# A change to a kernel

A Trainium2 kernel in raw Bass. Each change is traced through the code before it is run; then its result is given, and at the end why.

## The inputs

From the reference program:

~~~python
kernel_name = 'mk_hybrid_d2_jaxref_r8_4ea434'
~~~

The reference program's inputs, by name, type and shape:

~~~text
L0_attn_a_x: float32 [2, 1024, 128]
L0_attn_a_qkv_w: float32 [384, 128]
L0_attn_a_qkv_b: float32 [384]
L0_attn_a_out_w: float32 [128, 128]
L0_attn_a_out_b: float32 [128]
L0_attn_b_W_in: float32 [256, 128]
L0_attn_b_b_in: float32 [256]
L0_attn_b_W_s: float32 [128, 128]
L0_attn_b_b_s: float32 [128]
L0_attn_b_W_o: float32 [128, 128]
L0_attn_b_b_o: float32 [128]
L0_ffn_w_gate: int32 [384, 128]
L0_ffn_w_up: int32 [384, 128]
L0_ffn_w_down: int32 [128, 384]
L1_attn_a_W_q: float32 [128, 128]
L1_attn_a_W_k: float32 [128, 128]
L1_attn_a_W_v: float32 [128, 128]
L1_attn_a_W_o: float32 [128, 128]
L1_attn_a_W_down_kv: float32 [128, 32]
L1_attn_a_W_up_k: float32 [32, 128]
L1_attn_a_W_up_v: float32 [32, 128]
L1_attn_b_in_proj_w: float32 [560, 128]
L1_attn_b_conv_w: float32 [128, 1, 4]
L1_attn_b_conv_b: float32 [128]
L1_attn_b_out_proj_w: float32 [128, 144]
L1_attn_b_ln_g: float32 [128]
L1_attn_b_ln_b: float32 [128]
L1_attn_b_gn_g: float32 [128]
L1_attn_b_gn_b: float32 [128]
L1_attn_b_A_log: float32 [128, 16]
L1_attn_b_D: float32 [128]
L1_ffn_w1_w: float32 [512, 128]
L1_ffn_w1_s: float32 [512]
L1_ffn_w2_w: float32 [512, 128]
L1_ffn_w2_s: float32 [512]
L1_ffn_h1_w: float32 [512, 512]
L1_ffn_h1_s: float32 [512]
L1_ffn_h2_w: float32 [512, 512]
L1_ffn_h2_s: float32 [512]
L1_ffn_w3_w: float32 [128, 512]
L1_ffn_w3_s: float32 [128]
~~~

## The kernel

This version passes the check below. Parts that the changes do not touch are left out, as marked.

~~~python
from contextlib import ExitStack
import numpy as np
import concourse.bass as bass
from concourse import mybir
F32 = mybir.dt.float32
BF16 = mybir.dt.bfloat16
I32 = mybir.dt.int32
U8 = mybir.dt.uint8
ALU = mybir.AluOpType
ACT = mybir.ActivationFunctionType
AX_X = mybir.AxisListType.X
P = 128
B, S = 2, 1024
TOK = B * S
CH = 512
NCH = TOK // CH
H, HD = 16, 8
GH = 4
# ... lines 19 to 24 stand in the diff
HID0, HID1 = 384, 512
NJ0, NJ1 = HID0 // P, HID1 // P
QSCALE = 1.0 / 127.0
DS, KW = 16, 4
NKT = S // P
LAMBDA = 0.01
KP = 48
MROWS = 2
NGRP = B * NG
NEG = -1.0e30
def win_start(t):
    return min(max(QT * t - WIN, 0), CH - P)
def win_queries(t):
    return QT * t, min(QT * (t + 1), CH)
def shape_constants():
    p = np.arange(P)
    f = np.float32
    same = lambda w: (p[:, None] // w == p[None, :] // w).astype(f)
# ... lines 43 to 56 stand in the diff
        for a in range(NG):
# ... lines 58 to 64 stand in the diff
        ok = np.abs(win_start(t) + p[:, None] - np.arange(q0, q1)[None, :]) <= WIN
        m[:, q0:q1][ok] = 1
    c["window"] = m
    oh = np.zeros((P, DS // 4, 32), f)
    for i in range(DS // 4):
        oh[:, i, i] = 1.0 / P
    c["statecol"] = oh.reshape(P, -1)
    tri = np.zeros((P, 2 * DS), f)
# ... lines 73 to 76 left out
    for half in range(2):
# ... lines 78 to 88 left out
def build(nc, W, out):
    ctx = ExitStack()
    with ctx:
        def sb(name, shape, dt=F32):
            return ctx.enter_context(nc.sbuf_tensor(name, shape, dt))
        sems = {}
        def sem(name):
            if name not in sems:
                sems[name] = ctx.enter_context(nc.semaphore(name))
            return sems[name]
        PS = ctx.enter_context(nc.psum_tensor("PS", [P, 8, CH], F32))
        XP = sb("XP", [P, TOK])
        XR = sb("XR", [P, TOK])
        XN = sb("XN", [P, TOK])
        SQ = sb("SQ", [P, NCH, CH])
        loads = []
        ARENA = 124 * 1024
# ... lines 106 to 112 stand in the diff
            else:
                t = sb("w_" + name, [P, width], dt)
            loads.append((t, name))
            return t
        center, mean, ident = load("center", P), load("mean", P), load("ident", P)
        N_FIRST = len(loads)
# ... lines 119 to 129 stand in the diff
        wsT, bs_ = load("wsT", P), load("bs", 1)
        woT, bo_ = load("woT", P), load("bob", 1)
        N_EARLY = len(loads)
        w1T, w2T = load("w1T", HID1), load("w2T", HID1)
        h1T, h2T = load("h1T", NJ1 * HID1), load("h2T", NJ1 * HID1)
        w3T = load("w3T", HID1)
        scl = load("scl", 4 * NJ1 + 1)
        wqkv1, wlow = load("wqkv1", 3 * P), load("wlow", 3 * P)
        wo1 = load("wo1", NG * P)
        fixT = load("fixT", GH * P)
        minT = load("minT", 6 * P)
# ... lines 141 to 151 stand in the diff
            if at is None:
                at = arena_at[0]
                arena_at[0] += size
            assert at + size <= ARENA, (at, size)
            v = arena[:, at:at + size].bitcast(dt)
            if len(free) == 2:
                v = v.rearrange("p (a b) -> p a b", a=free[0])
            if len(free) == 3:
                v = v.rearrange("p (a b c) -> p a b c", a=free[0], b=free[1])
            if len(free) == 4:
                v = v.rearrange("p (a b c d) -> p a b c d", a=free[0], b=free[1], c=free[2])
            return v
        def chunk(c, n=CH):
            return bass.ts(c, n)
# ... lines 166 to 169 left out
        x_ready = sem("x_ready")
        x_in, w_first, w_a0, w_in, w_late = (sem(n) for n in ("x_in", "w_first", "w_a0", "w_in", "w_late"))
        consts_ready, ffn0_ready = sem("consts_ready"), sem("ffn0_ready")
        load_parts = ((w_first, 0, N_FIRST), (w_a0, N_FIRST, N_A0), (w_in, N_A0, N_EARLY), (w_late, N_EARLY, len(loads)))
        def wait_loads(eng, part):
            s, n0, n1 = load_parts[part]
            eng.wait_ge(s, 16 * (n1 - n0))
        def apart(eng):
# ... lines 178 to 184 stand in the diff
        ln_affine, ln_free = sem("ln_affine"), sem("ln_free")
        minus_half = sb("minus_half", [P, 2 * NW])
        VAR = sb("VAR", [P, 2, 2, 2 * NW])
        def spread_column(t, out_, column):
            return t.transpose(out_, column.broadcast_to((P, P)), ident[:])
        def ln_count(k, c):
            return 1 + NCH * k + c + 1
        def ln_at(bank):
            return NW * (bank % 2)
        def ln_pe(t, k, stage, src=None):
            src = src if src is not None else XP if stage < 2 else XR
            for c, bank in enumerate(LN_BANKS[k]):
                if src is XN:
                    t.wait_ge(ln_free, ln_count(k - 1, c))
                elif stage > 0:
                    t.wait_ge(x_ready, 2 + NCH * (stage - 1) + (c // 2 * 2 + 1 if stage == 2 else c))
# ... lines 201 to 209 left out
            for c, bank in enumerate(LN_BANKS[k]):
                t.wait_ge(ln_inverse, 2 * k + c // 2 + 1)
                for w in range(NW):
                    at = ln_at(bank) + w
                    mm = spread_column(t, PS[:, bank, w * P:(w + 1) * P], VAR[:, 1, c // 2, at:at + 1])
                mm.then_inc(ln_spread, 1)
        def ln_act(a, k, dst=None):
            for c, bank in enumerate(LN_BANKS[k]):
                a.wait_ge(ln_centered, NCH * k + c + 1)
                nc.scalar.activation(SQ[:, c, :], PS[:, bank, :], ACT.Square).then_inc(ln_squared, 1)
        def ln_pool(g, k):
            for half in range(2):
                g.wait_ge(ln_moved, 2 * k + half + 1)
                if half == 1:
                    g.wait_ge(ln_inverse, 2 * k + 1)
                nc.gpsimd.tensor_tensor(VAR[:, 1, half, :], VAR[:, 0, half, :], minus_half[:], ALU.pow
                                        ).then_inc(ln_inverse, 1)
        def ln_dve(v, k, dst=None, affine=None):
            dst = XN if dst is None else dst
            def move(half):
                v.wait_ge(ln_var, NCH * k + 2 * half + 2)
                b0 = min(LN_BANKS[k][2 * half:2 * half + 2])
                v.tensor_scalar(VAR[:, 0, half, :].rearrange("p (b w) -> p b w", b=2), PS[:, b0:b0 + 2, 0:NW], EPS, None,
                                ALU.add).then_inc(ln_moved, 1)
# ... lines 234 to 239 left out
            for c, bank in enumerate(LN_BANKS[k]):
# ... lines 241 to 243 left out
                if affine is None:
                    v.tensor_tensor(d, d, PS[:, bank, :], ALU.mult).then_inc(ln_free, 1)
                else:
                    v.scalar_tensor_tensor(out=d, in0=d, scalar=affine[0], in1=PS[:, bank, :],
                                           op0=ALU.mult, op1=ALU.mult).then_inc(ln_affine, 1)
                    v.wait_ge(ln_affine, c + 1)
                    v.tensor_scalar(d, d, affine[1], None, ALU.add).then_inc(ln_free, 1)
        RSUM = sb("RSUM", [P, 1, P])
        def sums_pe(t, bank, src, done):
            for a in range(NG):
                for w in range(NW):
                    mm = t.matmul(PS[32 * w:32 * w + 32, bank, 0:P], pick[:, 32 * a:32 * a + 32], src(a)[:, w * P:(w + 1) * P],
                                  start=(a == 0), stop=(a == NG - 1), skip_group_check=True)
            mm.then_inc(done, 1)
        def spread_sums_pe(t, bank, a, rsum, done):
            for w in range(NW):
                for g in range(GH):
                    row = 32 * w + GH * a + g
                    mm = t.matmul(PS[32 * g:32 * g + 32, bank, w * P:(w + 1) * P],
                                  ident[:, row:row + 1].broadcast_to((P, 32)), rsum, start=True, stop=True,
# ... lines 264 to 494 stand in the diff
        def f0_pe(t, use, k):
            def up(c, j):
                t.wait_ge(ln_free, ln_count(k, 0) + c)
                for b in range(NJ0):
                    m = NJ0 * NCH * use + NJ0 * c + b
                    r = (NJ0 * j + b) % 2
                    t.wait_ge(f0_h_free, m + 1)
# ... lines 502 to 505 left out
            def down(c, j):
                t.wait_ge(f0_h_free, 2 + NJ0 * NCH * use + NJ0 * c + NJ0)
                if j == 0:
                    t.wait_ge(ln_free, ln_count(k, NCH - 1))
                stage = (1, 3)[use]
                t.wait_ge(x_ready, 1 + NCH * stage + c)
# ... lines 512 to 520 left out
        def f0_act(a, use):
            def body(c, j):
                for b in range(NJ0):
# ... lines 524 to 526 left out
                    a.wait_ge(f0_h_free, m + 1)
                    nc.scalar.activation(F0_SG[:, r, :], PS[:, r, :], ACT.Silu).then_inc(f0_silu, 1)
            pairs(a, body)
        def f0_dve(v, use, natural):
            def up(c, j):
                for b in range(NJ0):
# ... lines 533 to 535 left out
                    v.tensor_tensor(F0_H[:, j, b, :], F0_SG[:, r, :], PS[:, 2 + r, :], ALU.mult).then_inc(f0_h_free, 1)
            def down(c, j):
                v.wait_ge(f0_y, NCH * use + c + 1)
                if natural:
                    dst = XR[:, bass.ds((c - j) * CH, S)].rearrange("p (a two) -> p a two", two=2)[:, :, j]
                    v.tensor_tensor(dst, PS[:, 4, :], XP[:, chunk(c)], ALU.add).then_inc(x_ready, 1)
                else:
                    v.tensor_tensor(XR[:, chunk(c)], PS[:, 4, :], XR[:, chunk(c)], ALU.add).then_inc(x_ready, 1)
# ... lines 544 to 548 left out
        arena_at[0] = 0
        XV, GT, SV, SA = (place([NCH, CH]) for _ in range(4))
        assert arena_at[0] <= PK_AT
        arena_at[0] = PK_AT + PK_SIZE
        SBB, HS, XS = (place([NCH, CH]) for _ in range(3))
        b0_gv, b0_gate, b0_val, b0_s, b0_sv = sem("b0_gv"), sem("b0_gate"), sem("b0_val"), sem("b0_s"), sem("b0_sv")
        b0_a, b0_b, b0_h, b0_y, b0_t = sem("b0_a"), sem("b0_b"), sem("b0_h"), sem("b0_y"), sem("b0_t")
        def b0_pe(t, k):
            for c in range(NCH + 3):
                if c < NCH:
                    t.wait_ge(ln_free, ln_count(k, c if c < 2 else NCH - 1))
# ... lines 560 to 568 left out
        def b0_act(a):
            for c in range(NCH + 1):
                if c < NCH:
                    a.wait_ge(b0_gv, c + 1)
                    nc.scalar.activation(GT[:, c, :], PS[:, 2 * c, :], ACT.Sigmoid, bias=bin_[:, 0:1]).then_inc(b0_gate, 1)
                if c >= 1:
                    a.wait_ge(b0_s, c)
                    nc.scalar.activation(SV[:, c - 1, :], PS[:, 2 * c - 1, :], ACT.Tanh, bias=bs_[:, 0:1]).then_inc(b0_sv, 1)
        def b0_dve(v):
            def scan(c):
                v.wait_ge(b0_gate, c + 1)
                v.tensor_scalar(SA[:, c, :], GT[:, c, :], -1.0, 1.0, ALU.mult, ALU.add).then_inc(b0_a, 1)
                v.wait_ge(b0_sv, c + 1)
                v.tensor_tensor(SBB[:, c, :], GT[:, c, :], SV[:, c, :], ALU.mult).then_inc(b0_b, 1)
# ... lines 583 to 588 left out
            def residual(c):
                x = slice(c * CH, (c + 1) * CH)
                v.wait_ge(b0_y, c + 1)
                v.scalar_tensor_tensor(out=XS[:, c, :], in0=PS[:, c, :], scalar=bo_[:, 0:1], in1=XN[:, x],
                                       op0=ALU.add, op1=ALU.add).then_inc(b0_t, 1)
                v.wait_ge(b0_t, c + 1)
                v.tensor_tensor(XR[:, x], XR[:, x], XS[:, c, :], ALU.add).then_inc(x_ready, 1)
# ... lines 596 to 603 left out
        arena_at[0] = 0
# ... lines 605 to 607 left out
        PK = place([NSLOT, 2, 4, S], BF16)
# ... lines 609 to 611 left out
        arena_at[0] = 0
# ... lines 613 to 722 left out
        def a1_minus_ones(g):
            g.wait_ge(x_ready, 1 + NCH)
            g.wait_ge(ln_inverse, 2 * 2)
            for i, r in enumerate((32, 96)):
                rows = PK[r:r + KP + MROWS - 32, :, 1, :, :].rearrange("p n a t -> p n (a t)")
# ... lines 728 to 789 left out
        def unit_dve(v, u):
# ... lines 791 to 793 left out
            at = S - P - q * P
# ... lines 795 to 806 left out
        def maxima_dve(v, m):
# ... lines 808 to 810 left out
            rows = slice(0, 2 * NT1)
# ... lines 812 to 861 left out
        def pv_pe(t, T):
# ... lines 863 to 869 left out
            for m, (a_, b_, q) in enumerate(layout(T)[3]):
                for g in range(GH):
                    mm = t.matmul(PS[32 * g:32 * g + 32, O_BANK, q:q + b_ - a_], VG[:, n % 2, kt, g, :],
                                  PT[:, T % 2, g, a_:b_], start=(s % NKT == 0 and m == 0), stop=(s % NKT == NKT - 1),
                                  skip_group_check=True)
            mm.then_inc(pv_free, 1)
        def exp_act(a, T, i):
            e = GH * T + i
            a0_, a1_ = layout(T)[1]
# ... lines 879 to 881 left out
        def diag_exp_act(a, T):
            at = layout(T)[2]
# ... lines 884 to 916 left out
        def last_norm_dve(v, c):
            v.wait_ge(a1_bc, c - 1)
            v.tensor_tensor(output(c, LAST), output(c, LAST), PS[:, A1_SPREAD[c], :], ALU.mult).then_inc(a1_inv, 1)
        def a1_residual_dve(v, c):
            v.wait_ge(a1_y, c + 1)
            x = XR[:, c * CH:(c + 1) * CH]
            v.tensor_tensor(x, PS[:, A1_OUT[c], :], x, ALU.add).then_inc(x_ready, 1)
# ... lines 924 to 929 left out
        def a1_pe(t):
# ... lines 931 to 940 left out
            for T in range(NSTEP):
# ... lines 942 to 976 left out
                if T == LN5_AT:
                    t.wait_ge(x_ready, 1 + NCH * 4 + 2)
# ... lines 979 to 1004 left out
                    half_out(a, n - 1, 1)
                if is_diag(T):
                    diag_exp_act(a, T)
            half_out(a, NGRP - 1, 1)
        def a1_dve(v):
            a1_prep_dve(v)
            v.wait_ge(a1_lo_free, 8 + 4 * (NCH - 1))
            v.memset(SQ[:, 0, 0:3 * P], 0.0).then_inc(preload, 1)
            v.wait_ge(preload, 3)
            for u in range(LEAD):
                unit_dve(v, u)
                if u == NT1 - 1:
                    both_sides_dve(v, 0)
                if u == NT1 + 1:
                    maxima_dve(v, 0)
            for T in range(NSTEP):
                n, s = divmod(T, NS)
# ... lines 1022 to 1032 left out
                if s == RECIPROCAL_AT and n > 0:
                    v.wait_ge(den_in, 16 * n)
                    v.reciprocal(RS, RS).then_inc(den_r, 1)
# ... lines 1036 to 1052 left out
        def a1_sp(sp):
            sp.wait_ge(x_ready, 1 + NCH * 4)
# ... lines 1055 to 1062 left out
            def packs(n):
                for g in (1, 0, 3, 2):
                    for side, orders in ((0, ((0, 3, 0), (1, 2, 3), (2, 1, 5))), (2, ((None, 3, 0), (None, 2, 3), (None, 1, 5)))):
                        for piece, reps, at in orders:
                            rows = slice(row0(g) + at * HD, row0(g) + (at + reps) * HD)
# ... lines 1068 to 1074 left out
            def maxima(n):
                sp.wait_ge(m_l, n + 1)
                for half in range(2):
                    for k in range(2):
                        row = 64 * half + KP + k
                        dst = PK[row:row + 1, n % NSLOT, 0, :, :].rearrange("p a (t q) -> p (a t) q", q=P)
                        sp.dma_start(dst, MH[NT1 * half:NT1 * half + NT1, n % 2, k, :]).then_inc(pk_m, 16)
            def denominators(n):
                sp.wait_ge(o_free, 2 * n + 2)
                for g in range(GH):
                    sp.dma_start(dscr[n, g:g + 1, :], ON[32 * g + HD:32 * g + HD + 1, n, :]).then_inc(den_out, 16)
# ... lines 1086 to 1089 left out
            def reciprocals(n):
# ... lines 1091 to 1095 left out
                for g in range(GH):
                    sp.dma_start(RB[32 * g:32 * g + HD, :], rscr[n, g:g + 1, :].broadcast_to((HD, S))).then_inc(rec_in, 16)
# ... lines 1098 to 1123 left out
        arena_at[0] = 0
# ... lines 1125 to 1164 left out
        def spread_pe(t, pos, b, bank):
            t.wait_ge(ln_inverse, 10 + pos + 1)
            for j in range(2):
                for w in range(NW):
                    at = NW * j + w
# ... lines 1170 to 1187 left out
        def scale_dve(v, pos, b, bank, dst, affine=None):
# ... lines 1189 to 1199 left out
        def f1_pe(t, p, k0, k1):
            b = p % 2
            for k in range(k0, k1):
# ... lines 1203 to 1216 left out
                elif k < 40:
                    q, half = divmod(k - 8, 2)
# ... lines 1219 to 1229 left out
                else:
                    j, half = divmod(k - 40, 2)
# ... lines 1232 to 1238 left out
        def f1_act(a, p, k0, k1):
            for k in range(k0, k1):
                if k < 8:
# ... lines 1242 to 1245 left out
                    nc.scalar.activation(F1_SG[:, r, :], PS[:, 2 * r, :], ACT.Silu,
                                         scale=scl[:, S_W1 + blk:S_W1 + blk + 1]).then_inc(f1_silu, 1)
                elif k < 40 and k % 2 == 1:
# ... lines 1249 to 1252 left out
                    nc.scalar.activation(F1_H[F1_OUT[layer][j]][:, blk, :], PS[:, blk, :], ACT.Gelu,
                                         scale=scl[:, s0 + blk:s0 + blk + 1]).then_inc(f1_g, 1)
# ... lines 1255 to 1305 left out
        def m_evict_dve(v, c, bank0):
            j, at = c % 2, chunk(c)
# ... lines 1308 to 1737 left out
        PRELOADS = ((a1_lo_free, 8), (a1_v, 1))
        out_done = sem("out_done")
        preload = sem("preload")
        block = ctx.enter_context(nc.Block())
        @block.sync
        def _(sp):
            sp.dma_start(XP[:], W["xT"]).then_inc(x_in, 16)
            for done, n0, n1 in load_parts:
                for t, name in loads[n0:n1]:
                    sp.dma_start(t if name in early_at else t[:], W[name]).then_inc(done, 16)
            a1_sp(sp)
            for c in range(NCH):
                sp.wait_ge(x_f1, NCH + c + 1)
                sp.dma_start(out[:, chunk(c)], XR[:, chunk(c)]).then_inc(out_done, 16)
            sp.wait_ge(out_done, 16 * NCH)
        @block.tensor
        def _(t):
            t.wait_ge(x_in, 16)
# ... lines 1756 to 1762 stand in the diff
            f0_pe(t, 0, 1)
            ln_pe(t, 2, 2)
            wait_loads(t, 2)
            b0_pe(t, 2)
            ln_pe(t, 3, 3)
# ... lines 1768 to 1772 left out
        def _(a):
# ... lines 1774 to 1781 left out
            b0_act(a)
            ln_act(a, 3)
            f0_act(a, 1)
            ln_act(a, 4)
            a1_act(a)
# ... lines 1787 to 1802 stand in the diff
            v.tensor_scalar(ffn0[:], ffn0i, QSCALE, None, ALU.mult).then_inc(ffn0_ready, 1)
            a0_dve(v)
            ln_dve(v, 1)
            f0_dve(v, 0, True)
            ln_dve(v, 2)
# ... lines 1808 to 1814 left out
        def _(g):
            g.wait_ge(consts_ready, 1)
            for k in range(5):
# ... lines 1818 to 1822 left out
                if k == 3:
                    g.wait_ge(ln_inverse, 2 * 4)
                    a1_ones(g)
            a1_pool(g)
            late_pool(g)
def pad_heads(w):
    n = w.shape[1]
    r = np.zeros((P, NG, n), w.dtype)
# ... lines 1831 to 1836 stand in the diff
    i = {k: np.asarray(v) for k, v in inputs.items()}
    col = lambda a: a.reshape(-1, 1)
    w = shape_constants()
    w["xT"] = i["L0_attn_a_x"].reshape(B, S // 2, 2, P).transpose(3, 0, 2, 1).reshape(P, TOK)
# ... lines 1841 to 1847 stand in the diff
    w["wsT"], w["bs"] = i["L0_attn_b_W_s"].T, col(i["L0_attn_b_b_s"])
    w["woT"], w["bob"] = i["L0_attn_b_W_o"].T, col(i["L0_attn_b_b_o"])
    rows = lambda a: a.T.reshape(NJ1, P, -1).transpose(1, 0, 2).reshape(P, -1)
    w["w1T"], w["w2T"] = i["L1_ffn_w1_w"].T, i["L1_ffn_w2_w"].T
    w["h1T"], w["h2T"], w["w3T"] = rows(i["L1_ffn_h1_w"]), rows(i["L1_ffn_h2_w"]), rows(i["L1_ffn_w3_w"])
    w["scl"] = np.concatenate([i[f"L1_ffn_{n}_s"].reshape(-1, P).T for n in ("w1", "w2", "h1", "h2", "w3")], 1)
    w["wqkv1"] = np.concatenate([i[f"L1_attn_a_W_{n}"] for n in "qkv"], 1)
# ... lines 1855 to 1883 left out
~~~

## The check

Each version is built for the chip and then run in the instruction-level simulator with its race detector on. The run must end, and the outputs must be finite and agree with the reference within bounds. A version can fail by a data race, a semaphore race, a deadlock, NaN or inf, wrong values, a read of memory that it has not written, or a refusal by the build. The simulator fills memory that was never written with NaN and refuses most reads of bytes that still belong to an earlier tile. The race detector takes semaphore waits and drains, with what follows from them, as order. Queue order serves between TensorE's matmuls and transposes, except in the row-tile case below; on another engine it does not order a compute instruction's write after an earlier compute instruction's read, whatever the distance. It also counts as data races, when nothing orders them, two engines on one PSUM bank and 32-partition quadrant, reads included; two matmuls from different row tiles of one tiling mode into one bank and quadrant; and two Pool instructions in which different Q7 cores both read or both write the same 16 partitions, the cores being counted from each operand's start partition. A wait on an engine's compute instruction covers its earlier compute instructions. Most reads of SBUF or PSUM bytes last written under another tensor's name are refused, padding included.

## Change 1, to the kernel above

~~~diff
--- before.py
+++ after.py
@@ -19,6 +19,7 @@
 NG = H // GH
 EPS = 1e-5
 NORM_EPS = 1e-6
+TINY = 1e-37
 WIN = 8
 QT = P - 2 * WIN
 NT0 = -(-CH // QT)
@@ -43,14 +44,8 @@
     c = {}
     c["center"] = (np.eye(P) - 1.0 / P).astype(f)
     c["mean"] = np.full((P, P), 1.0 / P, f)
-    rows = np.zeros((2, P, 2 * H), f)
-    for n in range(2):
-        rows[n, :, n * H:(n + 1) * H] = p[:, None] // HD == np.arange(H)[None, :]
-    c["normrows"] = rows.transpose(1, 0, 2).reshape(P, -1)
-    back = np.zeros((CH // P, 2, P, P), f)
-    for w in range(CH // P):
-        back[w, :, 32 * w:32 * w + 32] = rows.transpose(0, 2, 1)
-    c["normback"] = back.transpose(2, 0, 1, 3).reshape(P, -1)
+    c["headsum"] = same(HD)
+    c["quad"] = (p[:, None] // HD % GH == np.arange(GH)[None, :]).astype(f)
     c["groupmean"] = same(P // 8) / 16
     pick = np.zeros((P, NG, 2, NG, GH), f)
     for g in range(GH):
@@ -58,7 +53,6 @@
             pick[32 * g + HD, a, :, a, g] = 1
     c["pick"] = pick.reshape(P, NG * 32)
     c["ident"] = np.eye(P, dtype=f)
-    c["headmask"] = (p[:, None] // HD == np.arange(H)[None, :]).astype(f)
     m = np.zeros((P, CH), f)
     for t in range(NT0):
         q0, q1 = win_queries(t)
@@ -106,7 +100,6 @@
         PK_AT, PK_SIZE = NGRP * S * 4, 2 * GH * 4 * S * 2
         arena = sb("arena", [P, ARENA], U8)
         early_at = {"ffn0i": ARENA - 4 * 3 * HID0, "window": ARENA - 4 * (3 * HID0 + CH)}
-        early_at["normback"] = early_at["window"] - 4 * 2 * CH
         def load(name, width, dt=F32):
             if name in early_at:
                 t = arena[:, early_at[name]:early_at[name] + 4 * width].bitcast(dt)
@@ -119,11 +112,9 @@
         qkvT = load("qkvT", 3 * P)
         bqk = load("bqk", 2)
         bvrow = load("bvrow", P)
-        normrows, headmask = load("normrows", 4 * H), load("headmask", H)
-        pick = load("pick", NG * 32)
-        normback = load("normback", 2 * CH)
+        headsum, quad = load("headsum", P), load("quad", GH)
         windowf = load("window", CH)
-        wo0, bo0 = load("wo0", NG * P), load("bo0", 1)
+        wo0, bo0 = load("wo0", GH * P), load("bo0", 1)
         N_A0 = len(loads)
         ffn0i = load("ffn0i", 3 * HID0, I32)
         winb, bin_ = load("winb", 2 * P), load("binb", 2)
@@ -141,11 +132,12 @@
         mout = load("mout", 2 * P)
         mvec = load("mvec", 2 + KW + 1 + 2 + 1 + DS)
         groupmean, statecol = load("groupmean", P), load("statecol", (DS // 4) * 32)
-        negrow = load("negrow", P)
+        negrow, pick = load("negrow", P), load("pick", NG * 32)
         tri = load("tri", 2 * DS)
         negb, trib = sb("negb", [P, P], BF16), sb("trib", [P, 2 * DS], BF16)
         ffn0 = sb("ffn0", [P, 3 * HID0])
         tiny = sb("tiny", [P, 32])
+        ones, eps = sb("ones", [P, 32]), sb("eps", [P, 2])
         arena_at = [0]
         def place(free, dt=F32, at=None):
             size = int(np.prod(free)) * (2 if dt == BF16 else 4)
@@ -178,7 +170,8 @@
             eng.sem_inc(passed[eng.engine], 1)
         passed = {nc.scalar.engine: sem("passed_act"), nc.vector.engine: sem("passed_dve")}
         NW = CH // P
-        LN_BANKS = {k: (4, 5, 6, 7) for k in (0, 1, 3, 7, 8)}
+        LN_BANKS = {k: (4, 5, 6, 7) for k in (0, 3, 7, 8)}
+        LN_BANKS[1] = (4, 5, 7, 6)
         LN_BANKS.update({2: (6, 7, 5, 4), 4: (6, 7, 5, 4), 5: (6, 7, 4, 5), 6: (2, 3, 6, 7)})
         ln_centered, ln_squared, ln_copied, ln_var = sem("ln_centered"), sem("ln_squared"), sem("ln_copied"), sem("ln_var")
         ln_moved, ln_inverse, ln_spread = sem("ln_moved"), sem("ln_inverse"), sem("ln_spread")
@@ -264,231 +257,251 @@
                                   skip_group_check=True)
             mm.then_inc(done, 1)
         arena_at[0] = 0
-        NKZ = 2 * GH
-        Q0, K0 = place([NCH, CH]), place([NCH, CH])
-        QS, KS = place([CH]), place([CH])
-        NRM = place([2, P])
-        VC = place([NCH, NT0, P])
-        VW = [place([NT0, H, 32]) for _ in range(2)]
-        KZ = place([NKZ, CH])
-        E0 = place([4, 2, CH])
-        OS = [place([NG, CH]) for _ in range(2)]
-        assert arena_at[0] <= early_at["normback"]
-        a0_qk, a0_v, a0_sq, a0_ssq, a0_raw = sem("a0_qk"), sem("a0_v"), sem("a0_sq"), sem("a0_ssq"), sem("a0_raw")
-        a0_vc, a0_vw, a0_root, a0_eps, a0_inv = sem("a0_vc"), sem("a0_vw"), sem("a0_root"), sem("a0_eps"), sem("a0_inv")
-        a0_back, a0_kn, a0_kz = sem("a0_back"), sem("a0_kn"), sem("a0_kz")
-        a0_kz_free, a0_s_free, a0_e_free = (sem("a0_kz_free"), sem("a0_s_free"), sem("a0_e_free"))
-        a0_o_free, a0_bc, a0_sum, a0_rs = sem("a0_o_free"), sem("a0_bc"), sem("a0_sum"), sem("a0_rs")
-        a0_on, a0_y, a0_masked = sem("a0_on"), sem("a0_y"), sem("a0_masked")
-        SBANK = [0, 1, 6, 7]
-        def a0_prep_pe(t):
-            for c in range(NCH + 1):
-                if c < NCH:
-                    x = XN[:, c * CH:(c + 1) * CH]
-                    t.wait_ge(ln_free, ln_count(0, c))
-                    if c > 0:
-                        t.wait_ge(a0_raw, 2 * c)
-                    t.matmul(PS[:, 0, :], qkvT[:, 0:P], x, start=True, stop=True)
-                    t.matmul(PS[:, 1, :], qkvT[:, P:2 * P], x, start=True, stop=True).then_inc(a0_qk, 1)
-                    if c > 0:
-                        t.wait_ge(a0_vc, c)
-                    for w in range(NT0):
-                        k0 = c * CH + win_start(w)
-                        mm = t.matmul(PS[:, 2 + w // 4, (w % 4) * P:(w % 4 + 1) * P], XN[:, k0:k0 + P],
-                                      qkvT[:, 2 * P:3 * P], start=(w % 4 == 0), stop=(w % 4 == 3 or w == NT0 - 1),
-                                      skip_group_check=True)
-                    mm.then_inc(a0_v, 1)
+        NWT = NCH * NT0
+        Q0, K0 = place([2, CH]), place([2, CH])
+        QZ = [place([GH, CH]) for _ in range(2)]
+        QKS, QKL = place([2, CH]), place([2, CH])
+        VC = [place([NT0, P]) for _ in range(2)]
+        E0 = [place([GH * GH * QT]) for _ in range(2)]
+        RD = [place([GH * QT]) for _ in range(2)]
+        OS = [place([GH, CH]) for _ in range(2)]
+        assert arena_at[0] <= early_at["window"]
+        a0_qk, a0_sq, a0_raw, a0_ss, a0_chain = sem("a0_qk"), sem("a0_sq"), sem("a0_raw"), sem("a0_ss"), sem("a0_chain")
+        a0_kn, a0_qz, a0_v, a0_vc = sem("a0_kn"), sem("a0_qz"), sem("a0_v"), sem("a0_vc")
+        a0_s, a0_s_free, a0_masked = sem("a0_s"), sem("a0_s_free"), sem("a0_masked")
+        a0_den, a0_pv, a0_rl, a0_rd, a0_on, a0_y = (sem(f"a0_{x}") for x in ("den", "pv", "rl", "rd", "on", "y"))
+        PV_BANK, DEN_BANK = 4, 5
+        def a0_banks(c):
+            return (0, 1) if c == 0 else (6, 7)
+        def a0_v_banks(c):
+            return (2, 3) if c == 0 else (7, 7)
+        def window_of(t):
+            c, w = divmod(t, NT0)
+            q0, q1 = win_queries(w)
+            return c, w, q0, q1, GH * (q1 - q0)
+        def queries(ap, n):
+            return ap.rearrange("p (h q) -> p h q", q=n)
+        def a0_qk_pe(t, c):
+            if c == 0:
+                t.wait_ge(ln_free, ln_count(0, 0))
+            else:
+                t.wait_ge(ln_free, ln_count(0, NCH - 1))
+            if c >= 2:
+                t.wait_ge(a0_vc, 2 * c)
+            if c >= 3:
+                t.wait_ge(x_ready, 1 + c - 2)
+            x = XN[:, c * CH:(c + 1) * CH]
+            for n, bank in enumerate(a0_banks(c)):
+                t.matmul(PS[:, bank, :], qkvT[:, n * P:(n + 1) * P], x, start=True, stop=True).then_inc(a0_qk, 1)
+        def a0_ss_pe(t, c):
+            for n, bank in enumerate(a0_banks(c)):
+                t.wait_ge(a0_sq, 2 * c + n + 1)
+                t.wait_ge(a0_raw, 2 * c + n + 1)
+                t.matmul(PS[:, bank, :], headsum[:], QKS[:, n, :], start=True, stop=True).then_inc(a0_ss, 1)
+        def a0_v_pe(t, c, part):
+            if c > 0:
+                t.wait_ge(a0_chain, 4 * c + 1)
+                if part == 1:
+                    t.wait_ge(a0_vc, 2 * c + 1)
+            for w in ((0, 1, 2, 3), (4,))[part]:
+                k0 = c * CH + win_start(w)
+                mm = t.matmul(PS[:, a0_v_banks(c)[part], w % 4 * P:(w % 4 + 1) * P], XN[:, k0:k0 + P], qkvT[:, 2 * P:3 * P],
+                              start=(w % 4 == 0), stop=(w in (3, 4)), skip_group_check=True)
+            mm.then_inc(a0_v, 1)
+        def a0_project_pe(t, c, heads):
+            if c + 2 < NCH:
+                t.wait_ge(a0_chain, 4 * (c + 2) + 1)
+            if c > 0:
+                t.wait_ge(x_ready, 1 + c)
+            t.wait_ge(a0_on, NT0 * (c + 1))
+            for j in heads:
+                mm = t.matmul(PS[:, 6, :], wo0[:, j * P:(j + 1) * P], OS[c % 2][:, j, :], start=(j == 0), stop=(j == GH - 1))
+            if heads[-1] == GH - 1:
+                mm.then_inc(a0_y, 1)
+        def a0_scores_pe(t, n):
+            c, w, q0, q1, m = window_of(n)
+            if w == 0:
+                t.wait_ge(a0_qz, GH * (c + 1))
+                t.wait_ge(a0_kn, 2 * (c + 1))
+            if n == 0:
+                t.wait_ge(a0_chain, 1)
+                t.wait_ge(a0_vc, 2)
+            else:
+                t.wait_ge(a0_s_free, 2 * n)
+            k0 = win_start(w)
+            for g in range(GH):
+                r = slice(32 * g, 32 * g + 32)
+                mm = t.matmul(PS[:, g, 0:m], K0[r, c % 2, k0:k0 + P], QZ[c % 2][r, :, q0:q1], start=True, stop=True,
+                              skip_group_check=True)
+            mm.then_inc(a0_s, 1)
+        def a0_values_pe(t, n):
+            c, w, q0, q1, m = window_of(n)
+            if n == 0:
+                t.wait_ge(ln_free, ln_count(0, NCH - 1))
+            else:
+                t.wait_ge(a0_rl, n)
+            t.wait_ge(a0_masked, 2 * n + 2)
+            for g in range(GH):
+                mm = t.matmul(PS[32 * g:32 * g + 32, DEN_BANK, 0:m], ones[:], E0[n % 2][:, g * m:(g + 1) * m], start=True, stop=True,
+                              skip_group_check=True)
+            mm.then_inc(a0_den, 1)
+            if n > 0:
+                t.wait_ge(a0_on, n)
+            if w == 0:
+                t.wait_ge(a0_vc, 2 * c + 2)
+            for g in range(GH):
+                mm = t.matmul(PS[32 * g:32 * g + 32, PV_BANK, 0:m], VC[c % 2][:, w, 32 * g:32 * g + 32], E0[n % 2][:, g * m:(g + 1) * m],
+                              start=True, stop=True, skip_group_check=True)
+            mm.then_inc(a0_pv, 1)
+        def a0_pe(t):
+            a0_qk_pe(t, 0)
+            a0_v_pe(t, 0, 0)
+            a0_v_pe(t, 0, 1)
+            a0_ss_pe(t, 0)
+            for n in range(NWT + 1):
+                c, w = divmod(n, NT0)
+                if n < NWT:
+                    a0_scores_pe(t, n)
+                    if c + 1 < NCH:
+                        if w == 0:
+                            a0_qk_pe(t, c + 1)
+                        if w == 1:
+                            a0_ss_pe(t, c + 1)
+                        if w == 3:
+                            a0_v_pe(t, c + 1, 0)
+                    if c > 0 and w == 2:
+                        a0_project_pe(t, c - 1, (0, 1))
+                    if c > 0 and w == 4:
+                        a0_project_pe(t, c - 1, (2, 3))
+                    if c + 1 < NCH and w == 4:
+                        a0_v_pe(t, c + 1, 1)
+                if n > 0:
+                    a0_values_pe(t, n - 1)
+            a0_project_pe(t, NCH - 1, (0, 1, 2, 3))
+        def a0_square_act(a, c):
+            for n, bank in enumerate(a0_banks(c)):
                 if c > 0:
-                    t.wait_ge(a0_inv, c)
-                    if c > 1:
-                        t.wait_ge(a0_kn, 2 * (c - 1))
-                    for n in range(2):
-                        for w in range(NW):
-                            at = (2 * w + n) * P
-                            mm = t.matmul(PS[:, 6 + n, w * P:(w + 1) * P], normback[:, at:at + P],
-                                          NRM[:, (c - 1) % 2, :], start=True, stop=True, skip_group_check=True)
-                        mm.then_inc(a0_back, 1)
-                if c < NCH:
-                    if c == 0:
-                        t.wait_ge(ln_free, ln_count(0, NCH - 1))
-                    t.wait_ge(a0_sq, 2 * c + 2)
-                    if c > 1:
-                        t.wait_ge(a0_root, c - 1)
-                    for n, sq in enumerate((QS, KS)):
-                        for w in range(NW):
-                            mm = t.matmul(PS[32 * w:32 * w + 32, 4 + c % 2, 0:P], normrows[:, 32 * n:32 * n + 32],
-                                          sq[:, w * P:(w + 1) * P], start=(n == 0), stop=(n == 1),
-                                          skip_group_check=True)
-                    mm.then_inc(a0_ssq, 1)
-        def a0_prep_act(a):
-            for c in range(NCH):
-                a.wait_ge(a0_qk, c + 1)
+                    a.wait_ge(a0_ss, 2 * c)
+                a.wait_ge(a0_qk, 2 * c + n + 1)
+                nc.scalar.activation(QKS[:, n, :], PS[:, bank, :], ACT.Square, bias=bqk[:, n:n + 1]).then_inc(a0_sq, 1)
+        def a0_norm_act(a, c, part):
+            b0 = a0_banks(c)[0]
+            if part == 0:
+                a.wait_ge(a0_ss, 2 * c + 2)
                 if c > 0:
-                    a.wait_ge(a0_ssq, c)
-                nc.scalar.activation(QS, PS[:, 0, :], ACT.Square, bias=bqk[:, 0:1]).then_inc(a0_sq, 1)
-                nc.scalar.activation(KS, PS[:, 1, :], ACT.Square, bias=bqk[:, 1:2]).then_inc(a0_sq, 1)
-                a.wait_ge(a0_ssq, c + 1)
-                if c > 1:
-                    a.wait_ge(a0_back, 2 * (c - 1))
-                nc.scalar.activation(NRM[:, c % 2, :], PS[:, 4 + c % 2, 0:P], ACT.Sqrt).then_inc(a0_root, 1)
-        def a0_prep_dve(v):
-            for c in range(NCH + 1):
-                if c < NCH:
-                    for n, raw in enumerate((Q0, K0)):
-                        v.wait_ge(a0_sq, 2 * c + n + 1)
-                        v.tensor_scalar(raw[:, c, :], PS[:, n, :], bqk[:, n:n + 1], None, ALU.add).then_inc(a0_raw, 1)
-                    v.wait_ge(a0_v, c + 1)
-                    v.tensor_tensor(VC[:, c, 0:4, :], PS[:, 2, :].rearrange("p (w d) -> p w d", w=4),
-                                    bvrow[:].rearrange("p (w d) -> p w d", w=1).broadcast_to((P, 4, P)), ALU.add)
-                    v.tensor_tensor(VC[:, c, 4, :], PS[:, 3, 0:P], bvrow[:], ALU.add).then_inc(a0_vc, 1)
-                if c > 0:
-                    for n, raw in enumerate((Q0, K0)):
-                        v.wait_ge(a0_raw, 2 * (c - 1) + n + 1)
-                        v.wait_ge(a0_back, 2 * (c - 1) + n + 1)
-                        v.tensor_tensor(raw[:, c - 1, :], raw[:, c - 1, :], PS[:, 6 + n, :], ALU.mult).then_inc(a0_kn, 1)
-                if c < NCH:
-                    v.wait_ge(a0_root, c + 1)
-                    v.tensor_scalar(NRM[:, c % 2, :], NRM[:, c % 2, :], NORM_EPS, None, ALU.add).then_inc(a0_eps, 1)
-                    v.wait_ge(a0_eps, c + 1)
-                    v.reciprocal(NRM[:, c % 2, :], NRM[:, c % 2, :]).then_inc(a0_inv, 1)
+                    a.wait_ge(a0_kn, 2 * c)
+                nc.scalar.activation(QKL, PS[:, b0:b0 + 2, :], ACT.Ln, bias=eps[:, 0:1]).then_inc(a0_chain, 1)
+                a.wait_ge(a0_chain, 4 * c + 1)
+                nc.scalar.activation(QKL, QKL, ACT.Exp, scale=0.5).then_inc(a0_chain, 1)
+            else:
+                a.wait_ge(a0_chain, 4 * c + 2)
+                nc.scalar.activation(QKL, QKL, ACT.Ln, bias=eps[:, 1:2]).then_inc(a0_chain, 1)
+                a.wait_ge(a0_chain, 4 * c + 3)
+                nc.scalar.activation(QKL, QKL, ACT.Exp, scale=-1.0).then_inc(a0_chain, 1)
+        def a0_exp_act(a, n):
+            m = window_of(n)[-1]
+            a.wait_ge(a0_s, n + 1)
+            if n > 1:
+                a.wait_ge(a0_pv, n - 1)
+            for half in range(2):
+                nc.scalar.activation(E0[n % 2][:, 2 * half * m:2 * (half + 1) * m].rearrange("p (g q) -> p g q", g=2),
+                                     PS[:, 2 * half:2 * half + 2, 0:m], ACT.Exp).then_inc(a0_s_free, 1)
+        def a0_inverse_act(a, n):
+            m = window_of(n)[-1]
+            a.wait_ge(a0_den, n + 1)
+            if n > 1:
+                a.wait_ge(a0_on, n - 1)
+            nc.scalar.activation(RD[n % 2][:, 0:m], PS[:, DEN_BANK, 0:m], ACT.Ln).then_inc(a0_rl, 1)
+            a.wait_ge(a0_rl, n + 1)
+            nc.scalar.activation(RD[n % 2][:, 0:m], RD[n % 2][:, 0:m], ACT.Exp, scale=-1.0).then_inc(a0_rd, 1)
+        def a0_act(a):
+            a0_square_act(a, 0)
+            a0_norm_act(a, 0, 0)
+            a0_norm_act(a, 0, 1)
+            for n in range(NWT + 1):
+                c, w = divmod(n, NT0)
+                if n < NWT:
+                    a0_exp_act(a, n)
+                    if c + 1 < NCH:
+                        if w == 0:
+                            a0_square_act(a, c + 1)
+                        if w in (1, 2):
+                            a0_norm_act(a, c + 1, w - 1)
+                if n > 0:
+                    a0_inverse_act(a, n - 1)
+        def a0_raw_dve(v, c):
+            for n, (raw, bank) in enumerate(zip((Q0, K0), a0_banks(c))):
+                if c >= 2:
+                    v.wait_ge(a0_qz, GH * (c - 1))
+                    v.wait_ge(a0_s, NT0 * (c - 1))
+                v.wait_ge(a0_sq, 2 * c + n + 1)
+                v.tensor_scalar(raw[:, c % 2, :], PS[:, bank, :], bqk[:, n:n + 1], None, ALU.add).then_inc(a0_raw, 1)
+        def a0_unit_dve(v, c):
+            v.wait_ge(a0_chain, 4 * c + 4)
+            v.wait_ge(a0_raw, 2 * c + 2)
+            for n, raw in enumerate((Q0, K0)):
+                v.tensor_tensor(raw[:, c % 2, :], raw[:, c % 2, :], QKL[:, n, :], ALU.mult).then_inc(a0_kn, 1)
+        def a0_v_dve(v, c, part):
+            v.wait_ge(a0_v, 2 * c + part + 1)
+            if part == 0:
+                if c >= 2:
+                    v.wait_ge(a0_pv, NT0 * (c - 1))
+                v.tensor_tensor(VC[c % 2][:, 0:4, :], PS[:, a0_v_banks(c)[0], :].rearrange("p (w d) -> p w d", w=4),
+                                bvrow[:].rearrange("p (w d) -> p w d", w=1).broadcast_to((P, 4, P)), ALU.add
+                                ).then_inc(a0_vc, 1)
+            else:
+                v.tensor_tensor(VC[c % 2][:, 4, :], PS[:, a0_v_banks(c)[1], 0:P], bvrow[:], ALU.add).then_inc(a0_vc, 1)
+        def a0_mask_dve(v, n):
+            c, w, q0, q1, m = window_of(n)
+            window = windowf[:, q0:q1].rearrange("p (o q) -> p o q", o=1).broadcast_to((P, 2 * GH, q1 - q0))
+            for half in range(2):
+                e = queries(E0[n % 2][:, 2 * half * m:2 * (half + 1) * m], q1 - q0)
+                v.wait_ge(a0_s_free, 2 * n + half + 1)
+                v.tensor_tensor(e, e, window, ALU.mult).then_inc(a0_masked, 1)
+        def a0_norm_dve(v, n):
+            c, w, q0, q1, m = window_of(n)
+            if w == 0 and c >= 2:
+                v.wait_ge(a0_y, c - 1)
+            v.wait_ge(a0_pv, n + 1)
+            v.wait_ge(a0_rd, n + 1)
+            v.tensor_tensor(OS[c % 2][:, :, q0:q1], queries(PS[:, PV_BANK, 0:m], q1 - q0), queries(RD[n % 2][:, 0:m], q1 - q0),
+                            ALU.mult).then_inc(a0_on, 1)
+        def a0_residual_dve(v, c):
+            v.wait_ge(a0_y, c + 1)
+            v.scalar_tensor_tensor(out=XP[:, chunk(c)], in0=PS[:, 6, :], scalar=bo0[:, 0:1], in1=XP[:, chunk(c)],
+                                   op0=ALU.add, op1=ALU.add).then_inc(x_ready, 1)
+        def a0_dve(v):
+            a0_raw_dve(v, 0)
+            a0_v_dve(v, 0, 0)
+            a0_v_dve(v, 0, 1)
+            a0_unit_dve(v, 0)
+            v.wait_ge(a0_kn, 2)
+            for j in range(GH):
+                v.tensor_scalar(QZ[0][:, j, :], Q0[:, 0, :], quad[:, j:j + 1], None, ALU.mult).then_inc(a0_qz, 1)
+            for n in range(NWT + 1):
+                c, w = divmod(n, NT0)
+                if n < NWT:
+                    a0_mask_dve(v, n)
+                    if c + 1 < NCH:
+                        if w == 0:
+                            a0_raw_dve(v, c + 1)
+                        if w == 2:
+                            a0_unit_dve(v, c + 1)
+                        if w in (3, 4):
+                            a0_v_dve(v, c + 1, w - 3)
+                    if c > 0 and w == 4:
+                        a0_residual_dve(v, c - 1)
+                if n > 0:
+                    a0_norm_dve(v, n - 1)
+            a0_residual_dve(v, NCH - 1)
         def a0_pool(g):
-            g.wait_ge(a0_vw, 1)
-            g.wait_ge(ln_inverse, 2 * 1)
-            for c in range(NCH):
-                g.wait_ge(a0_vc, c + 1)
-                if c > 0:
-                    g.wait_ge(a0_vw, c + 1)
-                if c > 1:
-                    g.wait_ge(a0_e_free, 4 + 8 * (c - 1))
-                nc.gpsimd.tensor_copy(VW[c % 2][:, :, :, 0:HD],
-                                      VC[:, c, :, :].rearrange("p w (h d) -> p w h d", h=H)).then_inc(a0_vw, 1)
-            g.wait_ge(a0_vw, 1 + NCH)
-        A0_SUM, A0_SPREAD, A0_OUT = (4, 0), ((4,), (1, 2)), (5, 3)
-        def a0_sums_pe(t, c, j):
-            t.wait_ge(a0_o_free, c * NG + NG + 2)
-            t.wait_ge(a0_on, 2 + c * NG)
-            sums_pe(t, A0_SUM[j], lambda a: OS[j][:, a, :], a0_sum)
-        def a0_spread_pe(t, c, a, banks):
-            if a == 0:
-                t.wait_ge(a0_rs, c + 1)
-            t.wait_ge(a0_on, 2 + c * NG + a + 1 - len(banks))
-            spread_sums_pe(t, banks[a % len(banks)], a, RSUM[:, 0, :], a0_bc)
-        def a0_project_pe(t, c, j, a):
-            if a == 0:
-                t.wait_ge(x_ready, c + 1)
-            t.wait_ge(a0_on, 2 + c * NG + a + 1)
-            mm = t.matmul(PS[:, A0_OUT[j], :], wo0[:, a * P:(a + 1) * P], OS[j][:, a, :], start=(a == 0), stop=(a == NG - 1))
-            if a == NG - 1:
-                mm.then_inc(a0_y, 1)
-        def a0_heads_pe(t, i, j):
-            c = i * 2 + j
-            if j == 0:
-                t.wait_ge(x_ready, c + 1)
-            for hp in range(10):
-                if hp < 8:
-                    t.wait_ge(a0_s_free, c * 8 + hp + 1)
-                    for h in (2 * hp, 2 * hp + 1):
-                        bank = SBANK[h % 4]
-                        t.wait_ge(a0_kz, c * H + h + 1)
-                        for w in range(NT0):
-                            q0, q1 = win_queries(w)
-                            mm = t.matmul(PS[:, bank:bank + 1, q0:q1], KZ[:, h % NKZ, win_start(w):win_start(w) + P],
-                                          Q0[:, bass.ds(c, 1), q0:q1], start=True, stop=True, skip_group_check=True)
-                        mm.then_inc(a0_kz_free, 1)
-                if hp >= 2:
-                    pr = hp - 2
-                    t.wait_ge(a0_masked, c * 8 + pr + 1)
-                    if pr % 2 == 0:
-                        t.wait_ge(a0_o_free, c * NG + pr // 2 + 1)
-                    if pr == 0:
-                        t.wait_ge(a0_vw, c + 2)
-                    for w in range(NT0):
-                        q0, q1 = win_queries(w)
-                        for h in (2 * pr, 2 * pr + 1):
-                            g = h % GH
-                            mm = t.matmul(PS[32 * g:32 * g + 32, 2 + (h // GH) % 2, q0:q1], VW[j][:, w, h, :],
-                                          E0[:, pr % 4, h % 2, q0:q1], start=(w == 0), stop=(w == NT0 - 1),
-                                          skip_group_check=True)
-                    mm.then_inc(a0_e_free, 1)
-                if j == 1:
-                    if hp == 1:
-                        a0_sums_pe(t, i * 2, 0)
-                    if 2 <= hp < 2 + NG:
-                        a0_spread_pe(t, i * 2, hp - 2, A0_SPREAD[0])
-                    if 4 <= hp < 4 + NG:
-                        a0_project_pe(t, i * 2, 0, hp - 4)
-        def a0_pe(t):
-            a0_prep_pe(t)
-            t.wait_ge(a0_kn, 2 * NCH)
-            with t.Fori(0, NCH // 2) as i:
-                a0_heads_pe(t, i, 0)
-                a0_heads_pe(t, i, 1)
-                a0_sums_pe(t, i * 2 + 1, 1)
-                for a in range(NG + 1):
-                    if a < NG:
-                        a0_spread_pe(t, i * 2 + 1, a, A0_SPREAD[1])
-                    if a > 0:
-                        a0_project_pe(t, i * 2 + 1, 1, a - 1)
-        def a0_act(a):
-            a0_prep_act(a)
-            with a.Fori(0, NCH) as c:
-                for pr in range(8):
-                    a.wait_ge(a0_kz_free, NKZ + c * H + 2 * pr + 2)
-                    a.wait_ge(a0_e_free, c * 8 + pr + 1)
-                    b0 = SBANK[(2 * pr) % 4]
-                    nc.scalar.activation(E0[:, pr % 4, :, :], PS[:, b0:b0 + 2, :], ACT.Exp).then_inc(a0_s_free, 1)
-        def a0_dve(v):
-            a0_prep_dve(v)
-            v.wait_ge(a0_kn, 2 * NCH)
-            def kz(c, h):
-                v.wait_ge(a0_kz_free, c * H + h + 1)
-                v.tensor_scalar(KZ[:, h % NKZ:h % NKZ + 1, :], K0[:, bass.ds(c, 1), :], headmask[:, h:h + 1], None,
-                                ALU.mult).then_inc(a0_kz, 1)
-            def mask(c, pr):
-                v.wait_ge(a0_s_free, 2 + c * 8 + pr + 1)
-                window = windowf.rearrange("p (o q) -> p o q", o=1).broadcast_to((P, 2, CH))
-                v.tensor_tensor(E0[:, pr % 4, :, :], E0[:, pr % 4, :, :], window, ALU.mult).then_inc(a0_masked, 1)
-            def take_o(c, j, a):
-                v.wait_ge(a0_e_free, 4 + c * 8 + 2 * a + 2)
-                v.tensor_copy(OS[j][:, a, :], PS[:, 2 + a % 2, :]).then_inc(a0_o_free, 1)
-            def invert(c, j):
-                v.wait_ge(a0_sum, c + 1)
-                v.reciprocal(RSUM[:, 0, :], PS[:, A0_SUM[j], 0:P]).then_inc(a0_rs, 1)
-            def norm_o(c, j, a):
-                v.wait_ge(a0_bc, c * NG + a + 1)
-                bank = A0_SPREAD[j][a % len(A0_SPREAD[j])]
-                v.tensor_tensor(OS[j][:, a, :], OS[j][:, a, :], PS[:, bank, :], ALU.mult
-                                ).then_inc(a0_on, 1)
-            def residual(c, j):
-                v.wait_ge(a0_y, c + 1)
-                v.scalar_tensor_tensor(out=XP[:, chunk(c)], in0=PS[:, A0_OUT[j], :], scalar=bo0[:, 0:1], in1=XP[:, chunk(c)],
-                                       op0=ALU.add, op1=ALU.add).then_inc(x_ready, 1)
-            with v.Fori(0, NCH // 2) as i:
-                for j in range(2):
-                    c = i * 2 + j
-                    if j == 0:
-                        for h in range(NKZ):
-                            kz(c, h)
-                    for hp in range(1, 10):
-                        if hp < 9:
-                            mask(c, hp - 1)
-                        if j == 1:
-                            if hp == 2:
-                                invert(i * 2, 0)
-                            if 3 <= hp < 3 + NG:
-                                norm_o(i * 2, 0, hp - 3)
-                            if hp == 8:
-                                residual(i * 2, 0)
-                        if hp % 2 == 0 and (j == 0 or hp < 6):
-                            for h in range(GH):
-                                h += NKZ + (hp - 2) // 2 * GH
-                                kz(c + h // H, h % H)
-                        if hp % 2 == 1 and hp > 1:
-                            take_o(c, j, (hp - 3) // 2)
-                invert(i * 2 + 1, 1)
-                for a in range(NG):
-                    norm_o(i * 2 + 1, 1, a)
-                residual(i * 2 + 1, 1)
+            for c in range(1, NCH):
+                g.wait_ge(a0_kn, 2 * c + 1)
+                if c >= 2:
+                    g.wait_ge(a0_s, NT0 * (c - 1))
+                for j in range(GH):
+                    nc.gpsimd.tensor_tensor(QZ[c % 2][:, j, :], Q0[:, c % 2, :], quad[:, j:j + 1].broadcast_to((P, CH)),
+                                            ALU.mult).then_inc(a0_qz, 1)
         arena_at[0] = 0
         F0_SG, F0_H = place([2, CH]), place([2, NJ0, CH])
         f0_gu, f0_silu, f0_h_free, f0_y = sem("f0_gu"), sem("f0_silu"), sem("f0_h_free"), sem("f0_y")
@@ -1756,7 +1769,7 @@
             wait_loads(t, 0)
             ln_pe(t, 0, 0)
             wait_loads(t, 1)
-            t.wait_ge(consts_ready, 1)
+            t.wait_ge(consts_ready, 4)
             a0_pe(t)
             ln_pe(t, 1, 1)
             t.wait_ge(ffn0_ready, 1)
@@ -1787,16 +1800,12 @@
             late_act(a)
         @block.vector
         def _(v):
-            for at, (s, n) in enumerate(((x_ready, 1), (ln_free, 1), (a0_kz_free, NKZ), (a0_s_free, 2),
-                         (a0_e_free, 4), (a0_o_free, 2), (a0_on, 2), (f0_h_free, 2)) + PRELOADS):
+            for at, (s, n) in enumerate(((x_ready, 1), (ln_free, 1), (f0_h_free, 2)) + PRELOADS):
                 v.memset(tiny[:, at:at + 1], 0.0).then_inc(s, n)
             v.memset(minus_half[:], -0.5).then_inc(consts_ready, 1)
-            v.wait_ge(x_in, 16)
-            for z in VW:
-                v.memset(z, 0.0).then_inc(preload, 1)
-            v.wait_ge(preload, 2)
-            v.memset(VW[0][:, :, :, HD:HD + 1], 1.0)
-            v.memset(VW[1][:, :, :, HD:HD + 1], 1.0).then_inc(a0_vw, 1)
+            v.memset(ones[:], 1.0).then_inc(consts_ready, 1)
+            v.memset(eps[:, 0:1], TINY).then_inc(consts_ready, 1)
+            v.memset(eps[:, 1:2], NORM_EPS).then_inc(consts_ready, 1)
             ln_dve(v, 0)
             wait_loads(v, 1)
             wait_loads(v, 2)
@@ -1831,6 +1840,12 @@
     for h in range(H):
         r[32 * (h % GH):32 * (h % GH) + HD, h // GH] = w[h * HD:(h + 1) * HD]
     return r.reshape(P, NG * n)
+def one_head_rows(w):
+    n = w.shape[1]
+    r = np.zeros((P, GH, n), w.dtype)
+    for h in range(H):
+        r[HD * h:HD * h + HD, h % GH] = w[HD * h:HD * h + HD]
+    return r.reshape(P, GH * n)
 def kernel(**inputs):
     import concourse.bacc as bacc
     from concourse.bass_utils import run_bass_kernel_spmd as run
@@ -1841,7 +1856,8 @@
     w["qkvT"] = i["L0_attn_a_qkv_w"].T
     w["bqk"] = i["L0_attn_a_qkv_b"][:2 * P].reshape(2, P).T
     w["bvrow"] = np.broadcast_to(i["L0_attn_a_qkv_b"][2 * P:], (P, P))
-    w["wo0"], w["bo0"] = pad_heads(i["L0_attn_a_out_w"].T), col(i["L0_attn_a_out_b"])
+    w["wo0"] = one_head_rows(i["L0_attn_a_out_w"].T)
+    w["bo0"] = col(i["L0_attn_a_out_b"])
     w["ffn0i"] = np.concatenate([i["L0_ffn_w_gate"].T, i["L0_ffn_w_up"].T,
                                  i["L0_ffn_w_down"].T.reshape(NJ0, P, P).transpose(1, 0, 2).reshape(P, HID0)], 1)
     w["winb"], w["binb"] = i["L0_attn_b_W_in"].T, i["L0_attn_b_b_in"].reshape(2, P).T
~~~

### Trace

1. The diff, hunk by hunk.
   - `TINY` is added.
   - `normrows`, `normback` and `headmask` go; `headsum` [P,128] and `quad` [P,4] come. `wo0` becomes `GH * P` wide, and `pick` moves to the late loads.
   - `ones` [P,32] and `eps` [P,2] are new SBUF tensors.
   - `LN_BANKS[1]` becomes (4, 5, 7, 6).
   - The whole a0 stage is rewritten. Banks 0-3 take scores, 4 PV, 5 denominators, 6/7 Q, K, V and projection; there are new semaphores and new arena places.
   - The PE wait on `consts_ready` goes from 1 to 4.
   - The DVE prologue loses five seed increments, `v.wait_ge(x_in, 16)`, and the VW memsets with their `preload` increments. It gains three memsets on `consts_ready`.
   - `one_head_rows` builds `wo0`.

2. Arena space. Q0 and K0 take 4096 B each, QZ 16384, QKS and QKL 4096 each, VC 5120, E0 2·7168 = 14336, RD 3584, OS 16384. The sum is 72192 B. `early_at["window"]` is 126976 − 6656 = 120320, so the assert holds.

3. Shapes. QT = 112 and NT0 = 5. Windows 0 to 3 have m = 448 and window 4 has 64 queries, m = 256. Each matmul output is at most 448 fp32, inside one bank. Score g contracts partitions 32g..32g+31, giving four row tiles, but each writes its own bank g, so row tiles never share a bank. The denominators and values use full 128-row contraction and four column tiles in bank 5 or 4, with disjoint quadrants. The Trainium skill's PSUM page states that `first_mm` clears one bank over the written quadrants only, so the four `start=True` outputs do not disturb each other.

4. New constants. Does ACT read `eps` before it is written? `a0_norm_act` waits `a0_ss` 2, which PE posts after `t.wait_ge(consts_ready, 4)`. The four increments come from DVE memsets, so `eps` and `ones` are written. `quad` and `headsum` come before `N_A0`, under `wait_loads(t, 1)`, and Pool reaches `quad` behind `a0_kn` 3. Closed.

5. First chunk. PE writes banks 0 and 1 (`a0_qk` 1, 2), then V in banks 2 and 3. ACT squares, DVE copies raw, and `a0_ss_pe` waits both counts before overwriting. Ln posts `a0_chain` 1. `a0_scores_pe(0)` waits chain 1 and `a0_vc` 2, covering banks 0-3. QZ[0] needs `a0_qz` 4, posted by DVE after `a0_kn` 2. This is reachable.

6. Steady state, n = 7 (c=1, w=2).
   - Scores wait `a0_s_free` 14, two ACT exps per window for n = 0..6.
   - `a0_project_pe(0, (0,1))` waits chain 9, which `a0_norm_act(2, 0)` posts at n = 6, then `x_ready` is skipped for c = 0. It also waits `a0_on` 5, posted by `a0_norm_dve(4)` at DVE n = 5.
   - Exp(n) waits `a0_pv` n−1, so window n−2 has left E0[n%2].
   - RD's Ln waits `a0_on` n−1, for the same reason.
   - Values wait `a0_rl` n for bank 5 and `a0_on` n for bank 4.
   These counts agree.

7. Banks 6 and 7 across chunks. V of chunk c goes to bank 7 after chain 4c+1, when Ln has read it; part 1 waits `a0_vc` 2c+1. `a0_qk_pe(2)` at n = 5 waits `a0_vc` 4. `a0_qk_pe(3)` at n = 10 waits `x_ready` 2, posted by residual 0 at DVE n = 9. The projection of chunk 0 writes bank 6 after chain 9 has read it. No cycle appears.

8. Could Pool overwrite QZ in use? For c = 2 it waits `a0_s` 5, so chunk 0's scores have finished. DVE raw for c = 2 waits `a0_qz` 4 and `a0_s` 5 before replacing slot 0. For c = 3 it waits `a0_qz` 8, so Pool has read Q0 slot 1. Ordered.

9. The last trip and LN 1. `a0_project_pe(3)` waits `a0_on` 20, so banks 4 and 5 are drained. LN 1 puts c = 2 in bank 7 and c = 3 in bank 6, and c = 3 waits `x_ready` 5, the final residual that reads bank 6. `move` takes `min` of the pair, so the order 7, 6 is accepted.

10. The values themselves. Scores with `quad` select head HD·k rows where (row // 8) % 4 = j, so within quadrant g the product covers head 4g+j. Value rows 32g..32g+31 hold heads 4g..4g+3; `one_head_rows` keeps only rows of head 4g+j for slot j. The unwanted rows meet zero weights. Consistent.

11. Removed prologue waits. Nothing in the DVE code printed reads XP before `a0_residual_dve`, which is behind PE's `x_in` wait, so the removed `x_in` wait is harmless. The removed seeds belong to removed semaphores.

12. What else did the removed block supply? Before the change, `for z in VW: v.memset(z, 0.0).then_inc(preload, 1)` gave `preload` 2, checked by `v.wait_ge(preload, 2)`. The unchanged `a1_dve` has `v.memset(SQ[:, 0, 0:3 * P], 0.0).then_inc(preload, 1)` and then `v.wait_ge(preload, 3)`: 2 + 1 = 3. Afterwards the two VW increments are gone. Does the prologue raise `preload` elsewhere? `PRELOADS` names `a1_lo_free` and `a1_v`, not `preload`; the new memsets raise `consts_ready`. So after the SQ memset the count is 1, and the wait asks for 3. DVE stops there, before its first `unit_dve`. Left-out lines are not guessed at; the old arithmetic is exact without them.

13. Consequence. DVE never issues the a1 units, so `x_ready` never passes the a1 residuals; PE, ACT and the output DMAs, which wait on later counts, stall behind it. This holds on every schedule. The new a0 stage shows no race that would come first. The forecast is a hang in `a1_dve` at `v.wait_ge(preload, 3)`, with `preload` at 1.

Verdict before the run: it deadlocks (chance of passing: 6 in 100).

### Result

The version deadlocked.

~~~text
DeadlockException: Deadlock detected!
simulate(): machine quiescent with 61 timeline(s) still parked — deadlock:
  core 0 I-11175: parked on SemWait { wait: SyncWait { sync_type: semaphore, id: 195, ant_name: Some("pv_free"), wait_mode: sem_ge_imm, wait_value: Some(16), wait_reg: None }, receive_overhead_ns: 35 }
  core 0 I-1439: parked on SemWait { wait: SyncWait { sync_type: semaphore, id: 176, ant_name: Some("p1_free"), wait_mode: sem_ge_imm, wait_value: Some(1), wait_reg: None }, receive_overhead_ns: 29 }
[cut]
~~~

## Trying a fix

Step 12 found the fault: `preload` stops at 1 while `a1_dve` waits for 3. The printed `pv_free` 16 and `p1_free` 1 waits are likely downstream of it. Raising the SQ memset's increment to 3 restores the total, also for any left-out waiter.

~~~diff
--- before.py
+++ after.py
@@ -1023,5 +1023,5 @@
             a1_prep_dve(v)
             v.wait_ge(a1_lo_free, 8 + 4 * (NCH - 1))
-            v.memset(SQ[:, 0, 0:3 * P], 0.0).then_inc(preload, 1)
+            v.memset(SQ[:, 0, 0:3 * P], 0.0).then_inc(preload, 3)
             v.wait_ge(preload, 3)
             for u in range(LEAD):
~~~

The SQ memset alone now supplies all three counts on its completion, so the wait for 3 still covers it and DVE reaches its units. Compute increments above 1 already occur in the prologue. No space is added. The remaining risk is a second fault hidden behind the hang, such as the late load of `pick` or arena reuse after the new a0 stage, in lines not printed. Chance of passing: 85 in 100.

The patched version passed the check.

The pass confirms that the missing `preload` counts were the fault, and shows no second one behind it; the patched version was not run on a chip. The patch cures the fault: the wait for 3 is met only when the SQ memset has completed, so it adds no order and gives up nothing of the change. The gain for a left-out waiter is a supposition that the run does not test. Lowering the wait to 1 would be the other place to mend.

## Why change 1 failed

The rule comes from the code: a semaphore wait above the total of all increments never ends. Before the change, the two VW memsets in the prologue supplied the counts that the SQ memset did not, although the later wait had no use for VW itself. A chip's engine would wait on the same semaphore for ever, so a run there would hang as well (not run).

The trace in hindsight. Step 12 decided it, and the pass of the patched version settles under the check that the new a0 stage adds no other fault.

Step 11 is false in "The removed seeds belong to removed semaphores": of the five, `a0_s_free` and `a0_on` survive by name in the new stage. The slip does no harm, since the new waits on both, such as `t.wait_ge(a0_s_free, 2 * n)` and `t.wait_ge(a0_on, n)`, count from zero. In step 3, "at most 448 fp32" holds for the window matmuls only; the Q, K, head-sum and projection outputs are 512 wide, which still fits one bank. Steps 6 to 9 agree with the printed waits. That no left-out line makes up the missing `preload` counts was an inference, borne out by the deadlock and by the pass once they were supplied.

To carry over. When a change deletes a block whose instructions increment a semaphore that survives elsewhere, total the remaining increments and compare them with every unchanged wait on that semaphore.
